# A change to a kernel

A Trainium2 kernel in raw Bass. Each change is traced through the code before it is run; then its result is given, and at the end why.

## The inputs

From the reference program:

~~~python
kernel_name = 'mk_xattn_ffn_d2_seqx_r4_55fe3f'
~~~

The reference program's inputs, by name, type and shape:

~~~text
x: float32 [4, 1024, 256]
ctx_1024: float32 [4, 64, 256]
mask_Bx1xSxS2_ik0: int32 [4, 1, 1024, 64]
L0_xattn_Wq: float32 [256, 256]
L0_xattn_bq: float32 [256]
L0_xattn_Wk: float32 [256, 256]
L0_xattn_bk: float32 [256]
L0_xattn_Wv: float32 [256, 256]
L0_xattn_bv: float32 [256]
L0_xattn_Wo: float32 [256, 256]
L0_xattn_bo: float32 [256]
L0_ffn_q_w: float32 [256, 256]
L0_ffn_k_w: float32 [256, 256]
L0_ffn_v_w: float32 [256, 256]
L0_ffn_out_w: float32 [256, 256]
L0_ffn_gate_w: float32 [256, 256]
L0_ffn_gate_b: float32 [256]
L0_ffn_scale_w: float32 [16, 16]
L0_ffn_n1_g: float32 [256]
L0_ffn_n1_b: float32 [256]
L0_ffn_n2_g: float32 [256]
L0_ffn_n2_b: float32 [256]
L0_ffn_moe_gate_w: float32 [256, 8]
L0_ffn_moe_gate_b: float32 [8]
L0_ffn_w1: float32 [8, 256, 512]
L0_ffn_b1: float32 [8, 512]
L0_ffn_ln_g: float32 [8, 512]
L0_ffn_ln_b: float32 [8, 512]
L0_ffn_w2: float32 [8, 512, 256]
L0_ffn_b2: float32 [8, 256]
L0_ffn_res_scale: float32 [8]
L1_xattn_Wq: float32 [256, 256]
L1_xattn_bq: float32 [256]
L1_xattn_Wk: float32 [256, 256]
L1_xattn_bk: float32 [256]
L1_xattn_Wv: float32 [256, 256]
L1_xattn_bv: float32 [256]
L1_xattn_Wo: float32 [256, 256]
L1_xattn_bo: float32 [256]
L1_ffn_Wg: float32 [8, 256]
L1_ffn_W1: float32 [8, 512, 256]
L1_ffn_W2: float32 [8, 256, 512]
L1_ffn_W3: float32 [8, 512, 256]
~~~

## The kernel

This version passes the check below. Parts that the changes do not touch are left out, as marked.

~~~python
import concourse.bass as bass
from concourse import mybir
from contextlib import ExitStack
fp32 = mybir.dt.float32
bf16 = mybir.dt.bfloat16
i32 = mybir.dt.int32
u32 = mybir.dt.uint32
ALU = mybir.AluOpType
ACT = mybir.ActivationFunctionType
X = mybir.AxisListType.X
ds = bass.ds
P = 128
B, S, D = 4, 1024, 256
SC = 64
H = 16
DK = D // H
HALVES = D // P
TOKENS = B * S
TILES = TOKENS // P
CT = 4
CW = CT * P
CHUNKS = TOKENS // CW
HH = H // HALVES
# ... lines 24 to 26 left out
class Kit:
    def __init__(self, nc, ctx, prefix):
        self.nc, self.ctx, self.prefix = nc, ctx, prefix
# ... lines 30 to 36 left out
            def _(pool):
                first = 0
                for i, number in enumerate(self.numbers):
                    if i + 1 == len(self.numbers) or self.numbers[i + 1] != number + 1:
                        pool.sem_clear(range(self.numbers[first], number + 1))
                        first = i + 1
    def sb(self, name, shape, dt=fp32):
        return self.ctx.enter_context(self.nc.sbuf_tensor(self.prefix + name, shape, dt))
    def ps(self, name, shape):
        return self.ctx.enter_context(self.nc.psum_tensor(self.prefix + name, shape, fp32))
    def sem(self, name):
        semaphore = self.ctx.enter_context(self.nc.semaphore(self.prefix + name))
        self.numbers.append(semaphore.num)
        return semaphore
def bc(ap, axis, shape):
    return ap.unsqueeze(axis).broadcast_to(shape)
# ... lines 53 to 57 left out
class Context:
    def __init__(self, kit, w):
        self.w, self.loaded, self.issued = w, kit.sem("loaded"), False
        self.x_rest_loaded = None
        self.wts = kit.sb("wts", [P, 4, HALVES, D])
        self.ctxT = kit.sb("ctxT", [P, HALVES, B, 2, SC])
        self.bqk, self.bv, self.bo = kit.sb("bqk", [P, 2, HALVES]), kit.sb("bv", [P, D]), kit.sb("bo", [P, D])
    def issue(self, sp):
        w = self.w
        loads = [(self.wts[:], w["wts"].rearrange("f (k p) n -> p f k n", p=P))]
        loads += [(self.ctxT[:, k, :, twice, :], w["ctxT"][k * P:(k + 1) * P]) for twice in range(2) for k in range(HALVES)]
        loads += [(self.bqk[:], w["bqk"]), (self.bv[:], w["bv"].partition_broadcast(P)),
                  (self.bo[:], w["bo"].partition_broadcast(P))]
# ... lines 71 to 77 stand in the diff
    with ExitStack() as ctx:
        kit = Kit(nc, ctx, name + "_")
        sb, ps, sem = kit.sb, kit.ps, kit.sem
        kblk = sb("kblk", [P, B, HALVES, HH, SC])
        vblk = sb("vblk", [P, B, H // 2, 2, DK])
        if masked:
# ... lines 84 to 86 left out
            fillT = sb("fillT", [P, TOKENS], bf16)
            identrep = sb("identrep", [P, HH, SC], bf16)
        kbias = sb("kbias", [P, HALVES, HH])
        stats, mv = sb("stats", [P, 2, CT, 6]), sb("mv", [P, 2, CT, 2])
# ... lines 91 to 97 stand in the diff
        pT = sb("pT", [P, H // 2, CW])
# ... lines 99 to 104 stand in the diff
        mask_loaded, filled, identb_made, kbias_made = sem("mask_loaded"), sem("filled"), sem("identb_made"), sem("kbias_made")
        k_psum, kblk_made, v_psum, v_cleared, v_made = sem("k_psum"), sem("kblk_made"), sem("v_psum"), sem("v_cleared"), sem("v_made")
        v_banks = [cols[:, 2 + b // 2, b % 2 * D:(b % 2 + 1) * D] for b in range(B)]
        stats_done, ln_stats, var_done, rstd_ready = sem("stats_done"), sem("ln_stats"), sem("var_done"), sem("rstd_ready")
        xn_ready, xnT_psum, xnT_ready = sem("xn_ready"), sem("xnT_psum"), sem("xnT_ready")
        q_psum, qT_ready, bo_added = sem("q_psum"), sem("qT_ready"), sem("bo_added")
        rows_ready, max_done, mT_psum, mT_ready = sem("rows_ready"), sem("max_done"), sem("mT_psum"), sem("mT_ready")
        cols_ready, exp_ready, shapes_made, max_copied = sem("cols_ready"), sem("exp_ready"), sem("shapes_made"), sem("max_copied")
# ... lines 113 to 122 stand in the diff
                    sp.dma_start(mask_i[:], mask.rearrange("(t p) k -> p t k", p=P)).then_inc(mask_loaded, 16)
            @block.vector
            def _(dve):
                def place_values():
                    dve.wait_ge(v_cleared, 1)
                    for b in range(B):
                        dve.wait_ge(v_psum, 2 * (b // 2) + 2)
                        for a in range(2):
                            part = slice(SC * a, SC * (a + 1))
# ... lines 132 to 134 left out
                def place_key_bias():
                    dve.wait_ge(context.loaded, context.count)
                    nc.vector.tensor_tensor(kbias[:], bc(bqk[:, 1], 2, [P, HALVES, HH]), bc(headmask[:], 1, [P, HALVES, HH]),
                                            ALU.mult).then_inc(kbias_made, 1)
                def place_fill():
                    if masked:
                        nc.vector.tensor_copy(identb[:], ident[:]).then_inc(identb_made, 1)
                        for r in range(2):
                            part = slice(SC * r, SC * (r + 1))
                            nc.vector.tensor_copy(identrep[part], bc(ident[part, part], 1, [SC, HH, SC])).then_inc(identb_made, 1)
                        dve.wait_ge(mask_loaded, 16)
                        nc.vector.tensor_scalar(fill2[:, :, 0], mask_i[:], 0.0, FILL, ALU.is_equal, ALU.mult).then_inc(filled, 1)
                def moments(c):
# ... lines 148 to 158 left out
                def normalize_x(c):
# ... lines 160 to 178 left out
                def invert(c):
                    dve.wait_ge(den_psum, c + 1)
                    if c >= 1:
                        dve.wait_ge(spread_psum, c)
                    nc.vector.reciprocal(rden[:], front[:, 0, 0:P]).then_inc(rden_ready, 1)
                def normalize_o(c):
# ... lines 185 to 187 left out
                    nc.vector.tensor_tensor(split(oS[:]), split(oS[:]), front[:].rearrange("p r (h x) -> p h r x", h=HALVES),
                                            ALU.mult).then_inc(oT_ready, 1)
                def add_residual(c):
                    dve.wait_ge(bo_added, c + 1)
                    for bank in range(2):
                        dve.wait_ge(y_psum, 2 * c + bank + 1)
                        xs = x_sb[:, ds(CT * c + 2 * bank, 2), :]
                        nc.vector.tensor_tensor(xs, front[:, bank].rearrange("p (t d) -> p t d", t=2), xs,
                                                ALU.add).then_inc(y_added, 1)
                def attend(c):
                    if c >= 1:
                        invert(c - 1)
                    if c + 1 < CHUNKS:
                        maximum(c + 1, 0)
                    if c >= 1:
                        normalize_o(c - 1)
                    for t in (1, 2):
                        if c + 1 < CHUNKS:
                            maximum(c + 1, t)
                    if c >= 1:
# ... lines 208 to 226 stand in the diff
                normalize_o(CHUNKS - 1)
                add_residual(CHUNKS - 1)
            @block.gpsimd
            def _(pool):
                def make_rstd(c):
                    par = c % 2
                    pool.wait_ge(ln_stats, CT * (c + 1))
                    nc.gpsimd.tensor_tensor(var[:, par], mv[:, par, :, 1], eps_pow[:, 0], ALU.add).then_inc(var_done, 1)
                    pool.wait_ge(var_done, c + 1)
                    if c >= 2:
                        pool.wait_ge(xn_ready, CT * (c - 1))
                    nc.gpsimd.tensor_tensor(rstd[:, par], var[:, par], eps_pow[:, 1], ALU.pow).then_inc(rstd_ready, 1)
                def add_output_bias(c):
                    pool.wait_ge(xn_ready, CT * (c + 1))
                    xs = x_sb[:, CT * c:CT * (c + 1)]
                    nc.gpsimd.tensor_tensor(xs, xs, bc(bo[:], 1, [P, CT, D]), ALU.add).then_inc(bo_added, 1)
                def make_selector():
                    nc.gpsimd.memset(sel[:], 0.0).then_inc(shapes_made, 1)
                    for g in range(4):
                        pool.wait_ge(shapes_made, g + 1)
                        nc.gpsimd.affine_select(out=sel[:], in_=sel[:], compare_op=ALU.not_equal, fill=-1.0,
                                                base=-(32 * g + HH * (g // 2) + 2 * (g % 2)),
                                                pattern=[[-4, HALVES], [-1, 2], [0, SC]], channel_multiplier=1).then_inc(shapes_made, 1)
                def make_shares():
                    nc.gpsimd.memset(share[:], 0.0).then_inc(shapes_made, 1)
                    for a in range(2):
                        pool.wait_ge(shapes_made, 6 + a)
                        part = share[SC * a:SC * (a + 1)].rearrange("p j (b h) -> p j b h", b=2)
                        nc.gpsimd.affine_select(out=part, in_=part, compare_op=ALU.not_equal, fill=1.0, base=-a,
                                                pattern=[[-2, H // 2], [0, 2], [1, H]], channel_multiplier=0).then_inc(shapes_made, 1)
                    pool.wait_ge(shapes_made, 8)
                def make_spread():
                    nc.gpsimd.memset(spread[:], 0.0).then_inc(shapes_made, 1)
                    for r in range(2):
                        for j in range(2):
                            pool.wait_ge(shapes_made, 9 + 2 * r + j)
                            nc.gpsimd.affine_select(out=spread[:, j], in_=spread[:, j], compare_op=ALU.not_equal, fill=1.0,
# ... lines 264 to 271 stand in the diff
                        pool.wait_ge(shapes_made, 5)
                    if c == 3:
                        make_shares()
                    if c == 4:
                        make_spread()
                pool.wait_ge(context.loaded, context.count)
# ... lines 278 to 280 left out
            def _(act):
                def evacuate_xnT(c):
                    act.wait_ge(xnT_psum, c + 1)
                    if c >= 2:
                        act.wait_ge(q_psum, 2 * (c - 1))
# ... lines 286 to 292 stand in the diff
                    nc.scalar.activation(spread_out, cols[:, half, 0:B * SC].rearrange("p (b k) -> p b k", b=B), ACT.Identity,
                                         bias=kbias[:, half, h:h + 1], scale=headmask[:, h:h + 1]).then_inc(kblk_made, 1)
                def evacuate_fillT(c):
                    act.wait_ge(fill_psum, c + 1)
                    nc.scalar.activation(fillT[:, CW * c:CW * (c + 1)], cols[:, c % 4], ACT.Copy).then_inc(fillT_ready, 1)
                def exponential(c, half):
# ... lines 299 to 302 left out
                    for part in range(2):
                        nc.scalar.activation(pT[:, 4 * half + 2 * part:4 * half + 2 * part + 2], cols[:, 2 * part:2 * part + 2],
                                             ACT.Exp, scale=SCALE).then_inc(exp_ready, 1)
# ... lines 306 to 309 left out
                        act.wait_ge(o_psum, HALVES * c + half + 1)
                        nc.scalar.activation(oS[:, half], front[:, half], ACT.Copy).then_inc(oS_ready, 1)
                def evacuate_mT(c):
                    act.wait_ge(mT_psum, c + 1)
# ... lines 314 to 323 stand in the diff
                        evacuate_qT(c, half)
                    if c < 4:
                        act.wait_ge(k_psum, HALVES)
                        for n in range(4 * c, 4 * (c + 1)):
                            place_keys(n // HH, n % HH)
# ... lines 329 to 342 left out
            def _(pe):
                def transpose_xn(c):
                    pe.wait_ge(xn_ready, CT * (c + 1))
# ... lines 346 to 351 left out
                    last.then_inc(xnT_psum, 1)
                def project_q(c):
                    pe.wait_ge(xnT_ready, c + 1)
                    for half in range(HALVES):
                        if c >= 1:
                            pe.wait_ge(qT_ready, 2 * c + half - 1)
# ... lines 358 to 367 left out
                def scores(c, t):
# ... lines 369 to 371 left out
                    tokens = slice(n * P, (n + 1) * P)
                    if masked:
                        pe.wait_ge(fillT_ready, c + 1)
                        for r in range(2):
                            part = slice(SC * r, SC * (r + 1))
                            nc.tensor.matmul(rows[:, r], fillT[part, tokens], identrep[part], start=True, stop=False)
# ... lines 378 to 384 stand in the diff
                def transpose_max(c):
                    pe.wait_ge(max_copied, CT * (c + 1))
                    if c >= 1:
                        pe.wait_ge(exp_ready, 4 * c)
                    elif masked:
                        pe.wait_ge(fillT_ready, CHUNKS)
                    for t in range(CT):
                        last = nc.tensor.matmul(cols[:, 0, t * P:(t + 1) * P], mxr[c % 2][:, t], ident[:],
                                                start=True, stop=True)
                    last.then_inc(mT_psum, 1)
                def weights_of(c, half):
# ... lines 396 to 399 left out
                    tokens = slice(c * CW, (c + 1) * CW)
                    if masked:
                        for g in (0, 2, 1, 3):
                            part = slice(SC * (g // 2), SC * (g // 2 + 1))
# ... lines 404 to 410 stand in the diff
                        last = nc.tensor.matmul(cols[:, g], sel[part, half], mT[part], start=False, stop=True)
                    last.then_inc(cols_ready, 1)
                def weigh_values(c):
                    if c >= 1:
# ... lines 415 to 428 left out
                def spread_inverses(c):
                    pe.wait_ge(oS_ready, 2 * (c + 1))
                    pe.wait_ge(rden_ready, c + 1)
                    for half in range(HALVES):
                        for j in range(2):
                            for r in range(2):
                                part = slice(SC * r, SC * (r + 1))
# ... lines 436 to 467 left out
                pe.wait_ge(context.loaded, context.count)
                for half in range(HALVES):
                    for k in range(HALVES):
                        last = nc.tensor.matmul(cols[:, half, 0:B * SC], wts[:, 1, k, half * P:(half + 1) * P],
                                                ctxT[:, k, :, 0, :], start=(k == 0), stop=(k == HALVES - 1))
                    last.then_inc(k_psum, 1)
                for b in range(B):
                    for k in range(HALVES):
# ... lines 476 to 486 stand in the diff
                pe.wait_ge(shapes_made, 13)
                if masked:
                    pe.wait_ge(identb_made, 3)
# ... lines 490 to 497 stand in the diff
                denominators(CHUNKS - 1)
                spread_inverses(CHUNKS - 1)
                project_out(CHUNKS - 1)
# ... lines 501 to 509 left out
def self_attention(nc, x_sb, src_sb, attn, ident, eps_pow, w, q_parts, k_parts, v_dram, m_dram):
# ... lines 511 to 519 left out
    LOW, HIGH = slice(0, PAIRED), slice(PAIRED, GH)
# ... lines 521 to 541 left out
        proj, kit = Kit(nc, ctx, "sp_"), Kit(nc, ctx, "sa_")
        sb, ps, sem = kit.sb, kit.ps, kit.sem
# ... lines 544 to 548 left out
        qT, th, qrest, krest = halves(e[1], 0), halves(e[1], 1), halves(e[2], 0), halves(e[2], 1)
        swcol = proj.sb("swcol", [P, HALVES])
        swblk = proj.sb("swblk", [P, HALVES, P])
        stats, mv = proj.sb("stats", [P, CT, 6]), proj.sb("mv", [P, CT, 2])
        var, rstd = proj.sb("var", [P, CT]), proj.sb("rstd", [P, CT])
# ... lines 554 to 571 left out
        loaded, vt_ones, blk_made = proj.sem("loaded"), proj.sem("vt_ones"), proj.sem("blk_made")
        stats_done, ln_stats, var_done, rstd_ready = (proj.sem("stats_done"), proj.sem("ln_stats"), proj.sem("var_done"),
                                                      proj.sem("rstd_ready"))
        xn_ready, xnT_psum, srcT_ready = proj.sem("xn_ready"), proj.sem("xnT_psum"), proj.sem("srcT_ready")
        v_psum, v_ready, q_psum, k_psum, z_psum = (proj.sem("v_psum"), proj.sem("v_ready"), proj.sem("q_psum"),
                                                   proj.sem("k_psum"), proj.sem("z_psum"))
        qT_ready, th_ready, q_scaled = proj.sem("qT_ready"), proj.sem("th_ready"), proj.sem("q_scaled")
# ... lines 579 to 684 left out
                def make_rstd(c):
                    pool.wait_ge(ln_stats, CT * (c + 1))
                    nc.gpsimd.tensor_tensor(var[:], mv[:, :, 1], eps_pow[:, 0], ALU.add).then_inc(var_done, 1)
                    pool.wait_ge(var_done, c + 1)
                    if c >= 1:
                        pool.wait_ge(xn_ready, CT * c)
                    nc.gpsimd.tensor_tensor(rstd[:], var[:], eps_pow[:, 1], ALU.pow).then_inc(rstd_ready, 1)
                    pool.wait_ge(rstd_ready, c + 1)
# ... lines 693 to 761 left out
                def maximum(a, k):
                    head, t, half, use = k // (2 * CT), k // 2 % CT, k % 2, a_use(a, k)
                    dve.wait_ge(a_filled, use + 1)
                    nc.vector.tensor_reduce(mhalf[a % 2][:, half, head:head + PAIRED + 1:PAIRED, t], aps[a_slot(use)][:], axis=X,
                                            op=ALU.max).then_inc(a_used, 1)
# ... lines 767 to 789 left out
                def normalize_x(c):
                    dve.wait_ge(rstd_ready, c + 1)
                    dve.wait_ge(ln_stats, CT * (c + 1))
                    for t in range(CT):
                        nc.vector.tensor_scalar(src_sb[:, CT * c + t], x_sb[:, CT * c + t], mv[:, t, 0:1], rstd[:, t:t + 1],
                                                ALU.subtract, ALU.mult).then_inc(xn_ready, 1)
# ... lines 796 to 1087 left out
REGION = TOKENS + P
MT = TILES + E8 - 1
# ... lines 1090 to 1093 left out
        kit = Kit(nc, ctx, "ao_")
        src_sb, ident = src_rows[:, :, 0:D], k["ident"]
        mark, before, slot_i, tile_expert, tile_row = (routing[n] for n in ("mark", "before", "slot_i", "tile_expert", "tile_row"))
        TABLE, CONSTANTS = E8 + 1, 6
        sb, ps, sem = kit.sb, kit.ps, kit.sem
# ... lines 1099 to 1110 left out
        expert, shift = sb("expert", [1, MT]), sb("shift", [1, MT])
# ... lines 1112 to 1115 left out
        stats, mv = ([sb(f"{n}{i}", [P, CT, k]) for i in range(2)] for n, k in (("stats", 6), ("mv", 2)))
        var, rstd = ([sb(f"{n}{i}", [P, CT]) for i in range(2)] for n in ("var", "rstd"))
# ... lines 1118 to 1120 left out
        gate_loaded, loaded, cleared = sem("gate_loaded"), sem("loaded"), sem("cleared")
# ... lines 1122 to 1125 left out
        stats_done, ln_stats, var_done, rstd_ready = sem("stats_done"), sem("ln_stats"), sem("var_done"), sem("rstd_ready")
# ... lines 1127 to 1170 left out
                def invert(c):
                    par = c % 2
                    pool.wait_ge(ln_stats, CT * (c + 1))
                    if c >= 2:
                        pool.wait_ge(yn_ready, CT * (c - 1))
                    nc.gpsimd.tensor_tensor(var[par][:], mv[par][:, :, 1], eps_pow[:, 0], ALU.add).then_inc(var_done, 1)
                    pool.wait_ge(var_done, c + 1)
                    nc.gpsimd.tensor_tensor(rstd[par][:], var[par][:], eps_pow[:, 1], ALU.pow).then_inc(rstd_ready, 1)
# ... lines 1179 to 1414 left out
def expert_tiles(nc, ident, eps_pow, w, ew, tile_expert, tile_row, gathered_in, moe_out, y_stored):
    U, AHEAD, LOADED, KEPT = 4, 3, 6, len(y_stored)
    with ExitStack() as ctx:
        kit = Kit(nc, ctx, "ex_")
        sb, ps, sem = kit.sb, kit.ps, kit.sem
# ... lines 1420 to 1425 left out
        stats, mv = sb("stats", [P, 2, 6]), sb("mv", [P, 2, 2])
        var, rstd = sb("var", [P, 2]), sb("rstd", [P, 2])
# ... lines 1428 to 1433 left out
        xT_psum, xT_ready, h_psum, hb_ready, stats_done, ln_stats = (sem("xT_psum"), sem("xT_ready"), sem("h_psum"),
                                                                     sem("hb_ready"), sem("stats_done"), sem("ln_stats"))
        token_kept = sem("token_kept")
        var_done, rstd_ready, hn_ready = sem("var_done"), sem("rstd_ready"), sem("hn_ready")
# ... lines 1438 to 1444 left out
        with nc.Block() as block:
# ... lines 1446 to 1543 left out
                def finish(k, j):
                    e = expert(dve, k)
                    dve.wait_ge(y_psum, k + 1)
                    dve.wait_ge(xb_ready, k + 3)
                    nc.vector.scalar_tensor_tensor(out=xb[k % KEPT][:], in0=yps[j % 2][:, 0:D], scalar=ew["rs"][:, ds(e, 1)],
                                                   in1=xb[k % KEPT][:], op0=ALU.mult, op1=ALU.add).then_inc(y_ready, 1)
# ... lines 1550 to 1568 left out
            def _(pool):
                def make_rstd(k, j):
                    par = slice(j % 2, j % 2 + 1)
                    pool.wait_ge(ln_stats, k + 1)
                    nc.gpsimd.tensor_tensor(var[:, par], mv[:, j % 2, 1:2], eps_pow[:, 0, 0:1], ALU.add).then_inc(var_done, 1)
                    pool.wait_ge(var_done, k + 1)
                    nc.gpsimd.tensor_tensor(rstd[:, par], var[:, par], eps_pow[:, 1, 0:1], ALU.pow).then_inc(rstd_ready, 1)
# ... lines 1576 to 1591 left out
                def scatter(k, j):
                    pool.wait_ge(y_ready, k + 3)
                    pool.indirect_dma_start(out=moe_out, out_offset=bass.IndirectOffsetOnAxis(ap=token[k % KEPT][:, 0:1], axis=0),
# ... lines 1595 to 1598 left out
                add_b2(0, 0, 0)
                for k in range(AHEAD):
                    make_rstd(k, k)
# ... lines 1602 to 1700 stand in the diff
                trif=sb("trif", [P, P]), tri=sb("tri", [P, P], bf16), ones=sb("ones", [P, P], bf16))
def make_constants(nc, kit, k, load):
    made = kit.sem("constants_made")
    with nc.Block() as block:
        @block.sync
        def _(sp):
            load(sp)
# ... lines 1708 to 1735 left out
        context.x_rest_loaded = rest_loaded
# ... lines 1737 to 1740 left out
def self_attention_moe(nc, kit, x_sb, k, w, make_next_context, next_layer):
# ... lines 1742 to 1745 left out
    gathered_in = nc.dram_tensor("expert_in", (E8 * REGION + (E8 - 1) * P, ROW), fp32, kind="Internal").ap()
    moe_out = nc.dram_tensor("moe_out", (TOKENS + (2 * E8 - 1) * P, D), fp32, kind="Internal").ap()
    ident, eps_pow = k["ident"], k["eps_pow"]
    w = dict(w, headmask=k["headmask"])
    with ExitStack() as ctx:
        own = Kit(nc, ctx, "sm_")
        src_rows = own.sb("src", [P, TILES, ROW])
        src_sb = src_rows[:, :, 0:D]
        wsum = own.sb("wsum", [P, TILES])
        with ExitStack() as ctx2:
# ... lines 1756 to 1761 left out
            routing = dict(mark=sb("mark", [P, TILES, E8], bf16), before=sb("before", [P, TILES + 1, E8], bf16),
                           slot_i=sb("slot_i", [P, TILES], i32),
                           tile_expert=sb("tile_expert", [1, MT], i32), tile_row=sb("tile_row", [1, MT], i32),
                           scattered=kit.sem("tokens_scattered"))
            y_stored = [kit.sem(f"rows_stored{i}") for i in range(6)]
# ... lines 1767 to 1770 left out
            def issue(sp, loads, semaphore):
                for dst, source in loads:
                    sp.dma_start(dst, source).then_inc(semaphore, 16)
                return 16 * len(loads)
            def load_vectors(sp):
                ew["b_count"] = issue(sp, [(ew["b1"][:].rearrange("p e f -> p (e f)"), w["b1"].partition_broadcast(P)),
                                          (ew["b2"][:].rearrange("p e f -> p (e f)"), w["b2"].partition_broadcast(P)),
                                          (ew["g"][:], w["ln_g"]), (ew["bt"][:], w["ln_b"]),
                                          (ew["rs"][:], w["res_scale"].partition_broadcast(P))], ew["b_loaded"])
            def load_w1(sp):
                ew["w_count"] = issue(sp, [(ew["w1"][:, half], w["w1"][:, half * P:(half + 1) * P, :].rearrange("e p f -> p e f"))
                                          for half in range(HALVES)], ew["w_loaded"])
            def load_w2(sp, f):
                ew["w_count"] += issue(sp, [(ew["w2"][:, f], w["w2"][:, f * P:(f + 1) * P, :].rearrange("e p d -> p e d"))],
                                       ew["w_loaded"])
# ... lines 1786 to 1794 stand in the diff
def token_scores(nc, x_sb, ident, eps_pow, w, sc, sc_rows, xn_dram, out):
    with ExitStack() as ctx:
        kit = Kit(nc, ctx, "ts_")
        sb, ps, sem = kit.sb, kit.ps, kit.sem
        turnstile = sem("turnstile")
        wg = sb("wg", [P, HALVES, E8])
        stats, mv = [sb(f"stats{i}", [P, CT, 6]) for i in range(2)], [sb(f"mv{i}", [P, CT, 2]) for i in range(2)]
        var, rstd = sb("var", [P, 2, CT]), sb("rstd", [P, 2, CT])
        xn = [sb(f"xn{i}", [P, CT, D]) for i in range(2)]
# ... lines 1804 to 1808 left out
        loaded, x_stored = sem("loaded"), sem("x_stored")
        xn_stored, spread = [sem(f"xn_stored{i}") for i in range(2)], sem("spread")
        stats_done, ln_stats, var_done, rstd_ready = sem("stats_done"), sem("ln_stats"), sem("var_done"), sem("rstd_ready")
        xn_ready, xnT_psum, xnT_ready, s_psum, s_ready = (sem("xn_ready"), sem("xnT_psum"), sem("xnT_ready"), sem("s_psum"),
# ... lines 1813 to 1817 left out
        with nc.Block() as block:
            @block.sync
            def _(sp):
                sp.dma_start(wg[:], w["Wg"].rearrange("(k p) e -> p k e", p=P)).then_inc(loaded, 16)
                sp.dma_start(out.rearrange("(t p) d -> p t d", p=P), x_sb[:]).then_inc(x_stored, 16)
# ... lines 1823 to 1841 left out
                def moments(c, par):
                    if later(c, 2):
                        dve.wait_ge(xn_ready, CT * (c - 1))
                    for t in range(CT):
                        nc.vector.bn_stats(stats[par][:, t], x_sb[:, ds(CT * c + t, 1), :]).then_inc(stats_done, 1)
                    passed(dve, stats_done, CT * (c + 1), turnstile)
                    for t in range(CT):
                        nc.vector.bn_aggr(mv[par][:, t], stats[par][:, t]).then_inc(ln_stats, 1)
# ... lines 1850 to 1863 left out
            def _(pool):
                def body(i, par, c, more):
                    pool.wait_ge(ln_stats, CT * (c + 1))
                    nc.gpsimd.tensor_tensor(var[:, par], mv[par][:, :, 1], eps_pow[:, 0], ALU.add).then_inc(var_done, 1)
                    pool.wait_ge(var_done, c + 1)
                    nc.gpsimd.tensor_tensor(rstd[:, par], var[:, par], eps_pow[:, 1], ALU.pow).then_inc(rstd_ready, 1)
                turns(pool, body)
# ... lines 1871 to 1911 left out
def choose_tokens(nc, k, sc, sc_rows, idx, wt, load_experts, gather):
    STEPS, TRIED, EARLY = 15, 3, 3
    LOW, HIGH = 32, CAP // 32
    with ExitStack() as ctx:
        kit = Kit(nc, ctx, "ct_")
        sb, sem = kit.sb, kit.sem
# ... lines 1918 to 1920 left out
        digits, shift, tries = (sb(n, [P, STEPS, TRIED], i32) for n in ("digits", "shift", "tries"))
        lane, same = sb("lane", [P, P], i32), sb("same", [P, P], bf16)
        trineg, mask, onesf = sb("trineg", [P, P], bf16), sb("mask", [P, 2 * E8, TILES]), sb("onesf", [P, P])
# ... lines 1924 to 1943 left out
        step, made, lane_made, same_ready = sem("step"), sem("made"), sem("lane_made"), sem("same_ready")
# ... lines 1945 to 1952 left out
            def _(sp):
                load_experts(sp)
# ... lines 1955 to 2144 left out
        kit = Kit(nc, ctx, "sw_")
        sb, ps, sem = kit.sb, kit.ps, kit.sem
# ... lines 2147 to 2163 left out
            def _(sp):
                for e in range(E8 - 3):
                    sp.wait_ge(y_psum, CAPT * (e + 1))
                    load(sp, e + 3, e % 3)
# ... lines 2168 to 2298 left out
def decoder(nc, a, out):
    with ExitStack() as ctx:
        kit = Kit(nc, ctx, "x_")
        x_sb = kit.sb("x", [P, TILES, D])
        of = lambda layer: {name[len(layer):]: ap for name, ap in a.items() if name.startswith(layer)}
        k = allocate_constants(kit)
        context = lambda layer, ctx: Context(Kit(nc, ctx, f"c{layer}_"), dict(of(f"L{layer}_xattn_"), ctxT=a["ctxT"]))
        with ExitStack() as ctx2:
            first = context(0, ctx2)
# ... lines 2308 to 2314 stand in the diff
    import concourse.bacc as bacc
    from concourse.bass_utils import run_bass_kernel_spmd
    def take(name):
        return np.asarray(inputs[name])
    def columns(v):
        return v.reshape(2, 128).T
    arrays = {"x": take("x").reshape(4096, 256), "ctxT": take("ctx_1024").transpose(2, 0, 1),
              "mask": take("mask_Bx1xSxS2_ik0").reshape(4096, 64)}
# ... lines 2323 to 2351 left out
~~~

## The check

Each version is built for the chip and then run in the instruction-level simulator with its race detector on. The run must end, and the outputs must be finite and agree with the reference within bounds. A version can fail by a data race, a semaphore race, a deadlock, NaN or inf, wrong values, a read of memory that it has not written, or a refusal by the build. The simulator fills memory that was never written with NaN and refuses most reads of bytes that still belong to an earlier tile.

## Change 1, to the kernel above

~~~diff
--- before.py
+++ after.py
@@ -71,7 +71,7 @@
         for dst, source in loads:
             sp.dma_start(dst, source).then_inc(self.loaded, 16)
         self.issued, self.count = True, 16 * len(loads)
-def cross_attention(nc, x_sb, k_, context, mask, name):
+def cross_attention(nc, x_sb, k_, context, mask, name, combine=None):
     ident, eps_pow, headmask = k_["ident"], k_["eps_pow"], k_["headmask"]
     masked, rest_loaded = mask is not None, context.x_rest_loaded
     wts, ctxT, bqk, bv, bo = context.wts, context.ctxT, context.bqk, context.bv, context.bo
@@ -91,7 +91,7 @@
         var, rstd = sb("var", [P, 2, CT]), sb("rstd", [P, 2, CT])
         xn = sb("xn", [P, 2, CT, D])
         xnT = [sb(f"xnT{i}", [P, HALVES, CW]) for i in range(2)]
-        qT = sb("qT", [P, HALVES, TOKENS])
+        qT = sb("qT", [P, CHUNKS, HALVES, CW])
         sel = sb("sel", [P, HALVES, 2, SC])
         mx, mxr = sb("mx", [P, CT, H]), [sb(f"mxr{i}", [P, CT, HH, H]) for i in range(2)]
         mT = sb("mT", [P, CW])
@@ -99,6 +99,17 @@
         share, spread = sb("share", [P, H // 2, 2 * H]), sb("spread", [P, 2, HALVES, HH, DK])
         oS = sb("oS", [P, HALVES, CW])
         rden = sb("rden", [P, P])
+        if combine:
+            src_sb, wsum, moe_out, n2_g = combine
+            n2g, shift, xshift = sb("n2g", [P, D]), sb("shift", [P, 2, CT]), sb("xshift", [P, 2, CT])
+            zstats, zmv = sb("zstats", [P, 2, CT, 6]), sb("zmv", [P, 2, CT, 2])
+            zvar, zrstd = sb("zvar", [P, 2, CT]), sb("zrstd", [P, 2, CT])
+            yg = [qT[:, c].rearrange("p h (a d) -> p (h a) d", d=D) for c in range(CHUNKS)]
+            z = [pT[:, 2 * i:2 * i + 2].rearrange("p j (a d) -> p (j a) d", d=D) for i in range(4)]
+            g_loaded, y_loaded = sem("g_loaded"), [sem(f"y_loaded{c}") for c in range(CHUNKS)]
+            z_ready, zstats_done, z_stats = sem("z_ready"), sem("zstats_done"), sem("z_stats")
+            zvar_done, zrstd_ready, shift_ready = sem("zvar_done"), sem("zrstd_ready"), sem("shift_ready")
+            zn_ready, zg_ready, x_done, xshift_ready = sem("zn_ready"), sem("zg_ready"), sem("x_done"), sem("xshift_ready")
         front = ps("front", [P, HALVES, CW])
         rows = ps("rows", [P, HALVES, CW])
         cols = ps("cols", [P, 4, CW])
@@ -113,10 +124,17 @@
         o_psum, oS_ready, den_psum, rden_ready = sem("o_psum"), sem("oS_ready"), sem("den_psum"), sem("rden_ready")
         spread_psum, oT_ready = sem("spread_psum"), sem("oT_ready")
         y_psum, y_added, fill_psum, fillT_ready = sem("y_psum"), sem("y_added"), sem("fill_psum"), sem("fillT_ready")
-        q_banks = [rows[:, half] for half in range(HALVES)]
+        q_banks = [(cols if combine else rows)[:, half] for half in range(HALVES)]
         with nc.Block() as block:
             @block.sync
             def _(sp):
+                if combine:
+                    for c in range(CHUNKS):
+                        sp.dma_start(yg[c], moe_out[CW * c:CW * (c + 1)].rearrange("(t p) d -> p t d", p=P)).then_inc(y_loaded[c], 16)
+                        if c == 1:
+                            sp.dma_start(n2g[:], n2_g.partition_broadcast(P)).then_inc(g_loaded, 16)
+                        if c == 2:
+                            context.issue(sp)
                 if not context.issued:
                     context.issue(sp)
                 if masked:
@@ -208,19 +226,76 @@
                         add_residual(c - 1)
                     if c + 1 < CHUNKS:
                         maximum(c + 1, 3)
-                moments(0)
-                moments(1)
-                place_key_bias()
-                for c in range(CHUNKS):
-                    normalize_x(c)
-                    if c == 0:
-                        place_values()
-                    if c + 2 < CHUNKS:
-                        moments(c + 2)
-                    if c == 1:
-                        place_fill()
-                for t in range(CT):
-                    maximum(0, t)
+                def weighted_sum(c):
+                    par = c % 2
+                    dve.wait_ge(y_loaded[c], 16)
+                    for t in range(CT):
+                        nc.vector.scalar_tensor_tensor(out=z[c % 4][:, t], in0=yg[c][:, t], scalar=wsum[:, CT * c + t:CT * c + t + 1],
+                                                       in1=src_sb[:, CT * c + t], op0=ALU.mult, op1=ALU.add).then_inc(z_ready, 1)
+                    for t in range(CT):
+                        dve.wait_ge(z_ready, CT * c + t + 1)
+                        nc.vector.bn_stats(zstats[:, par, t], z[c % 4][:, t]).then_inc(zstats_done, 1)
+                    if c >= 2:
+                        dve.wait_ge(zvar_done, c - 1)
+                    for t in range(CT):
+                        dve.wait_ge(zstats_done, CT * c + t + 1)
+                        nc.vector.bn_aggr(zmv[:, par, t], zstats[:, par, t]).then_inc(z_stats, 1)
+                def make_shift(c):
+                    par = c % 2
+                    dve.wait_ge(zrstd_ready, c + 1)
+                    dve.wait_ge(z_stats, CT * (c + 1))
+                    if c >= 2:
+                        dve.wait_ge(zn_ready, CT * (c - 1))
+                    nc.vector.scalar_tensor_tensor(out=shift[:, par], in0=zmv[:, par, :, 0], scalar=-1.0, in1=zrstd[:, par],
+                                                   op0=ALU.mult, op1=ALU.mult).then_inc(shift_ready, 1)
+                    dve.wait_ge(shift_ready, c + 1)
+                def add_experts(c):
+                    xs = x_sb[:, CT * c:CT * (c + 1), :]
+                    dve.wait_ge(zg_ready, c + 1)
+                    nc.vector.tensor_tensor(xs, xs, z[c % 4], ALU.add).then_inc(x_done, 1)
+                    dve.wait_ge(x_done, c + 1)
+                def make_x_shift(c):
+                    par = c % 2
+                    dve.wait_ge(rstd_ready, c + 1)
+                    dve.wait_ge(ln_stats, CT * (c + 1))
+                    if c >= 2:
+                        dve.wait_ge(xn_ready, CT * (c - 1))
+                    nc.vector.scalar_tensor_tensor(out=xshift[:, par], in0=mv[:, par, :, 0], scalar=-1.0, in1=rstd[:, par],
+                                                   op0=ALU.mult, op1=ALU.mult).then_inc(xshift_ready, 1)
+                    dve.wait_ge(xshift_ready, c + 1)
+                if combine:
+                    weighted_sum(0)
+                    weighted_sum(1)
+                    for step in range(CHUNKS + 2):
+                        if step < CHUNKS:
+                            make_shift(step)
+                        if step + 2 < CHUNKS:
+                            weighted_sum(step + 2)
+                        if 1 <= step <= CHUNKS:
+                            add_experts(step - 1)
+                            moments(step - 1)
+                        if step >= 2:
+                            make_x_shift(step - 2)
+                        if step == 2:
+                            place_key_bias()
+                        if step == 4:
+                            place_values()
+                        if step >= 6:
+                            maximum(0, step - 6)
+                else:
+                    moments(0)
+                    moments(1)
+                    place_key_bias()
+                    for c in range(CHUNKS):
+                        normalize_x(c)
+                        if c == 0:
+                            place_values()
+                        if c + 2 < CHUNKS:
+                            moments(c + 2)
+                        if c == 1:
+                            place_fill()
+                    for t in range(CT):
+                        maximum(0, t)
                 for c in range(CHUNKS):
                     attend(c)
                 invert(CHUNKS - 1)
@@ -264,8 +339,37 @@
                                                     base=-(SC * r + 32 * j), pattern=[[-HH, HALVES], [-1, HH], [0, DK]],
                                                     channel_multiplier=1).then_inc(shapes_made, 1)
                     pool.wait_ge(shapes_made, 13)
+                def invert(c):
+                    par = c % 2
+                    pool.wait_ge(z_stats, CT * (c + 1))
+                    nc.gpsimd.tensor_tensor(zvar[:, par], zmv[:, par, :, 1], eps_pow[:, 0], ALU.add).then_inc(zvar_done, 1)
+                    pool.wait_ge(zvar_done, c + 1)
+                    if c >= 2:
+                        pool.wait_ge(zn_ready, CT * (c - 1))
+                    nc.gpsimd.tensor_tensor(zrstd[:, par], zvar[:, par], eps_pow[:, 1], ALU.pow).then_inc(zrstd_ready, 1)
+                    pool.wait_ge(zrstd_ready, c + 1)
+                def scale(c):
+                    pool.wait_ge(zn_ready, CT * (c + 1))
+                    nc.gpsimd.tensor_tensor(z[c % 4], z[c % 4], bc(n2g[:], 1, [P, CT, D]), ALU.mult).then_inc(zg_ready, 1)
+                    pool.wait_ge(zg_ready, c + 1)
                 nc.gpsimd.memset(vblk[:], 0.0).then_inc(v_cleared, 1)
-                for c in range(CHUNKS):
+                if combine:
+                    pool.wait_ge(v_cleared, 1)
+                    make_selector()
+                    pool.wait_ge(shapes_made, 5)
+                    invert(0)
+                    pool.wait_ge(g_loaded, 16)
+                    for step in range(CHUNKS + 1):
+                        if step + 1 < CHUNKS:
+                            invert(step + 1)
+                        if step < CHUNKS:
+                            scale(step)
+                        if step >= 1:
+                            make_rstd(step - 1)
+                            pool.wait_ge(rstd_ready, step)
+                    make_shares()
+                    make_spread()
+                for c in range(0 if combine else CHUNKS):
                     make_rstd(c)
                     if c == 2:
                         make_selector()
@@ -286,7 +390,7 @@
                     nc.scalar.activation(xnT[c % 2][:], front[:], ACT.Copy).then_inc(xnT_ready, 1)
                 def evacuate_qT(c, half):
                     act.wait_ge(q_psum, 2 * c + half + 1)
-                    nc.scalar.activation(qT[:, half, CW * c:CW * (c + 1)], q_banks[half], ACT.Identity,
+                    nc.scalar.activation(qT[:, c, half], q_banks[half], ACT.Identity,
                                          bias=bqk[:, 0, half:half + 1]).then_inc(qT_ready, 1)
                 def place_keys(half, h):
                     spread_out = kblk[:, :, half, h]
@@ -314,10 +418,47 @@
                     if c >= 1:
                         act.wait_ge(cols_ready, HALVES * c)
                     nc.scalar.activation(mT[:], cols[:, 0], ACT.Copy).then_inc(mT_ready, 1)
-                evacuate_xnT(0)
-                act.wait_ge(context.loaded, context.count)
-                act.wait_ge(kbias_made, 1)
-                for c in range(CHUNKS):
+                def normalize_z(c):
+                    par = c % 2
+                    act.wait_ge(shift_ready, c + 1)
+                    act.wait_ge(zrstd_ready, c + 1)
+                    act.wait_ge(z_ready, CT * (c + 1))
+                    for t in range(CT):
+                        nc.scalar.activation(z[c % 4][:, t], z[c % 4][:, t], ACT.Identity, bias=shift[:, par, t:t + 1],
+                                             scale=zrstd[:, par, t:t + 1]).then_inc(zn_ready, 1)
+                def normalize_rows(c):
+                    par = c % 2
+                    act.wait_ge(xshift_ready, c + 1)
+                    act.wait_ge(rstd_ready, c + 1)
+                    act.wait_ge(x_done, c + 1)
+                    if c >= 2:
+                        act.wait_ge(xnT_psum, c - 1)
+                    for t in range(CT):
+                        nc.scalar.activation(xn[:, par, t], x_sb[:, CT * c + t], ACT.Identity, bias=xshift[:, par, t:t + 1],
+                                             scale=rstd[:, par, t:t + 1]).then_inc(xn_ready, 1)
+                if combine:
+                    for step in range(CHUNKS + 4):
+                        if step < CHUNKS:
+                            normalize_z(step)
+                        if step == 2:
+                            act.wait_ge(kbias_made, 1)
+                        if 2 <= step < 4:
+                            act.wait_ge(k_psum, step - 1)
+                            for h in range(HH):
+                                place_keys(step - 2, h)
+                        if 3 <= step < CHUNKS + 3:
+                            evacuate_xnT(step - 3)
+                        if 2 <= step < CHUNKS + 2:
+                            normalize_rows(step - 2)
+                        if step >= 4:
+                            for half in range(HALVES):
+                                evacuate_qT(step - 4, half)
+                    act.wait_ge(x_done, CHUNKS)
+                else:
+                    evacuate_xnT(0)
+                    act.wait_ge(context.loaded, context.count)
+                    act.wait_ge(kbias_made, 1)
+                for c in range(0 if combine else CHUNKS):
                     if c + 1 < CHUNKS:
                         evacuate_xnT(c + 1)
                     for half in range(HALVES):
@@ -378,7 +519,7 @@
                     for half in range(HALVES):
                         for r in range(2):
                             part = slice(SC * r, SC * (r + 1))
-                            last = nc.tensor.matmul(rows[:, r, half * D:(half + 1) * D], qT[part, half, tokens],
+                            last = nc.tensor.matmul(rows[:, r, half * D:(half + 1) * D], qT[part, c, half, t * P:(t + 1) * P],
                                                     kblk[part, c // 2, half, CT * r:CT * (r + 1)],
                                                     start=not masked, stop=(not masked or half == 1))
                     last.then_inc(rows_ready, 1)
@@ -404,7 +545,7 @@
                             nc.tensor.matmul(cols[:, g], identrep[part, 0:2], fillT[part, tokens], start=True, stop=False)
                     for g in range(4):
                         part = slice(32 * g, 32 * (g + 1))
-                        nc.tensor.matmul(cols[:, g], kblk[part, c // 2, half, 2 * g:2 * g + 2], qT[part, half, tokens],
+                        nc.tensor.matmul(cols[:, g], kblk[part, c // 2, half, 2 * g:2 * g + 2], qT[part, c, half],
                                          start=not masked, stop=False)
                     for g in range(4):
                         part = slice(32 * g, 32 * (g + 1))
@@ -476,11 +617,21 @@
                         last = nc.tensor.matmul(v_banks[b], ctxT[:, k, b, :, :], wts[:, 2, k, :], start=(k == 0),
                                                 stop=(k == HALVES - 1))
                     last.then_inc(v_psum, 1)
-                transpose_xn(0)
-                for c in range(CHUNKS):
-                    if c + 1 < CHUNKS:
-                        transpose_xn(c + 1)
-                    project_q(c)
+                if combine:
+                    for c in range(CHUNKS):
+                        transpose_xn(c)
+                        if c == 0:
+                            pe.wait_ge(kblk_made, H)
+                        project_q(c)
+                        if 1 <= c <= CT:
+                            pe.wait_ge(qT_ready, HALVES)
+                            scores(0, c - 1)
+                else:
+                    transpose_xn(0)
+                    for c in range(CHUNKS):
+                        if c + 1 < CHUNKS:
+                            transpose_xn(c + 1)
+                        project_q(c)
                 pe.wait_ge(qT_ready, 2 * CHUNKS)
                 pe.wait_ge(kblk_made, H)
                 pe.wait_ge(v_made, 2 * B)
@@ -490,8 +641,9 @@
                     pe.wait_ge(filled, 2)
                     for c in range(CHUNKS):
                         transpose_fill(c)
-                for t in range(CT):
-                    scores(0, t)
+                if not combine:
+                    for t in range(CT):
+                        scores(0, t)
                 for c in range(CHUNKS):
                     attend(c)
                 weigh_values(CHUNKS - 1)
@@ -1602,99 +1754,6 @@
                 turns(pool, body)
                 for k in range(MT - 2, MT):
                     scatter(k, k % U)
-def combine_experts(nc, x_sb, src_sb, eps_pow, w, wsum, moe_out, load_next):
-    BUFFERS = 4
-    with ExitStack() as ctx:
-        kit = Kit(nc, ctx, "co_")
-        sb, sem = kit.sb, kit.sem
-        n2g = sb("n2g", [P, D])
-        yg = sb("yg", [P, TILES, D])
-        z = [sb(f"z{i}", [P, CT, D]) for i in range(BUFFERS)]
-        stats, mv = ([sb(f"{n}{i}", [P, CT, k]) for i in range(2)] for n, k in (("stats", 6), ("mv", 2)))
-        var, rstd, shift = ([sb(f"{n}{i}", [P, CT]) for i in range(2)] for n in ("var", "rstd", "shift"))
-        loaded, z_ready, stats_done, ln_stats = sem("loaded"), sem("z_ready"), sem("stats_done"), sem("ln_stats")
-        y_loaded = [sem(f"y_loaded{c}") for c in range(CHUNKS)]
-        var_done, rstd_ready, shift_ready = sem("var_done"), sem("rstd_ready"), sem("shift_ready")
-        zn_ready, zg_ready, x_done = sem("zn_ready"), sem("zg_ready"), sem("x_done")
-        with nc.Block() as block:
-            @block.sync
-            def _(sp):
-                for c in range(CHUNKS):
-                    sp.dma_start(yg[:, CT * c:CT * (c + 1)], moe_out[CW * c:CW * (c + 1)].rearrange("(t p) d -> p t d", p=P)
-                                 ).then_inc(y_loaded[c], 16)
-                    if c == 1:
-                        sp.dma_start(n2g[:], w["n2_g"].partition_broadcast(P)).then_inc(loaded, 16)
-                load_next(sp)
-            @block.gpsimd
-            def _(pool):
-                def invert(c):
-                    par = c % 2
-                    pool.wait_ge(ln_stats, CT * (c + 1))
-                    nc.gpsimd.tensor_tensor(var[par][:], mv[par][:, :, 1], eps_pow[:, 0], ALU.add).then_inc(var_done, 1)
-                    pool.wait_ge(var_done, c + 1)
-                    if c >= 2:
-                        pool.wait_ge(zn_ready, CT * (c - 1))
-                    nc.gpsimd.tensor_tensor(rstd[par][:], var[par][:], eps_pow[:, 1], ALU.pow).then_inc(rstd_ready, 1)
-                def scale(c):
-                    zs = z[c % BUFFERS]
-                    pool.wait_ge(zn_ready, CT * (c + 1))
-                    nc.gpsimd.tensor_tensor(zs[:], zs[:], bc(n2g[:], 1, [P, CT, D]), ALU.mult).then_inc(zg_ready, 1)
-                invert(0)
-                pool.wait_ge(loaded, 16)
-                for c in range(CHUNKS):
-                    if c + 1 < CHUNKS:
-                        invert(c + 1)
-                    scale(c)
-            @block.scalar
-            def _(act):
-                for c in range(CHUNKS):
-                    zs, par = z[c % BUFFERS], c % 2
-                    act.wait_ge(shift_ready, c + 1)
-                    act.wait_ge(rstd_ready, c + 1)
-                    act.wait_ge(z_ready, CT * (c + 1))
-                    for t in range(CT):
-                        nc.scalar.activation(zs[:, t], zs[:, t], ACT.Identity, bias=shift[par][:, t:t + 1],
-                                             scale=rstd[par][:, t:t + 1]).then_inc(zn_ready, 1)
-            @block.vector
-            def _(dve):
-                def moments(c):
-                    zs, par = z[c % BUFFERS], c % 2
-                    dve.wait_ge(y_loaded[c], 16)
-                    for t in range(CT):
-                        nc.vector.scalar_tensor_tensor(out=zs[:, t], in0=yg[:, CT * c + t],
-                                                       scalar=wsum[:, CT * c + t:CT * c + t + 1], in1=src_sb[:, CT * c + t],
-                                                       op0=ALU.mult, op1=ALU.add).then_inc(z_ready, 1)
-                    for t in range(CT):
-                        dve.wait_ge(z_ready, CT * c + t + 1)
-                        nc.vector.bn_stats(stats[par][:, t], zs[:, t]).then_inc(stats_done, 1)
-                    if c >= 2:
-                        dve.wait_ge(var_done, c - 1)
-                    for t in range(CT):
-                        dve.wait_ge(stats_done, CT * c + t + 1)
-                        nc.vector.bn_aggr(mv[par][:, t], stats[par][:, t]).then_inc(ln_stats, 1)
-                def make_shift(c):
-                    par = c % 2
-                    dve.wait_ge(rstd_ready, c + 1)
-                    dve.wait_ge(ln_stats, CT * (c + 1))
-                    if c >= 2:
-                        dve.wait_ge(zn_ready, CT * (c - 1))
-                    nc.vector.scalar_tensor_tensor(out=shift[par][:], in0=mv[par][:, :, 0], scalar=-1.0, in1=rstd[par][:],
-                                                   op0=ALU.mult, op1=ALU.mult).then_inc(shift_ready, 1)
-                    dve.wait_ge(shift_ready, c + 1)
-                def finish(c):
-                    xs = x_sb[:, CT * c:CT * (c + 1), :]
-                    dve.wait_ge(zg_ready, c + 1)
-                    nc.vector.tensor_tensor(xs, xs, z[c % BUFFERS][:], ALU.add).then_inc(x_done, 1)
-                    dve.wait_ge(x_done, c + 1)
-                moments(0)
-                moments(1)
-                for c in range(CHUNKS):
-                    make_shift(c)
-                    if c + 2 < CHUNKS:
-                        moments(c + 2)
-                    if c >= 1:
-                        finish(c - 1)
-                finish(CHUNKS - 1)
 def allocate_constants(kit):
     sb = kit.sb
     return dict(ident=sb("ident", [P, P]), eps_pow=sb("eps_pow", [P, 2, CT]), headmask=sb("headmask", [P, HH]),
@@ -1786,9 +1845,7 @@
             attention_out(nc, src_rows, attn, k, eps_pow, w, logits, top, topi, routing, wsum, gathered_in, load_vectors, load_w1,
                           load_w2)
             expert_tiles(nc, ident, eps_pow, w, ew, routing["tile_expert"], routing["tile_row"], gathered_in, moe_out, y_stored)
-        next_context = make_next_context(ctx)
-        combine_experts(nc, x_sb, src_sb, eps_pow, w, wsum, moe_out, next_context.issue)
-        next_layer(next_context)
+        next_layer(make_next_context(ctx), (src_sb, wsum, moe_out, w["n2_g"]))
 CAP = TOKENS // E8
 CAPT = CAP // P
 NV = 5
@@ -2308,7 +2365,7 @@
             make_constants(nc, kit, k, lambda sp: load_inputs(sp, kit, x_sb, a["x"], first))
             cross_attention(nc, x_sb, k, first, a["mask"], "xa0")
         self_attention_moe(nc, kit, x_sb, k, of("L0_ffn_"), lambda ctx2: context(1, ctx2),
-                           lambda second: cross_attention(nc, x_sb, k, second, None, "xa1"))
+                           lambda second, combine: cross_attention(nc, x_sb, k, second, None, "xa1", combine))
         token_choice_moe(nc, x_sb, k, of("L1_ffn_"), out)
 def kernel(**inputs):
     import numpy as np
~~~

### Trace

1. Hunks in order.
 - `cross_attention` gains `combine`. `qT` becomes [P, CHUNKS, HALVES, CW], the same bytes.
 - New tiles: n2g, shift, xshift, zstats, zmv, zvar, zrstd. New views: `yg[c]` over qT and `z[i]` over pT. 19 new semaphores.
 - `q_banks` moves from `rows` to cols banks 0 and 1 when combining. SP loads moe_out into `yg`, and n2g and the context weights between those loads.
 - DVE: weighted_sum, make_shift, add_experts, make_x_shift and a ten-step schedule. Pool: invert, scale and a nine-step schedule.
 - ACT: normalize_z, normalize_rows and a twelve-step schedule. PE: transpose, project and early scores in one loop.
 - `combine_experts` goes, and the caller passes a tuple.

2. Shapes and space. `pT[:, 2*i:2*i+2]` is [P,2,512]; splitting 512 into a=2, d=256 gives strides 512 and 256, which merge into four rows of 256. i=3 takes pT rows 6 and 7 of 8. `yg[7]` is qT[:,7], 1024 elements, merged likewise. New SBUF is n2g at 1 KiB plus under 1 KiB of statistics, while yg, z and the other old combine tiles vanish. `context.count` is set in the SP body, traced before the vector body reads it. Nothing here is refused.

3. Does a view outlive its bytes' first use? ACT writes `qT[:, c, half]` in evacuate_qT(c), after `q_psum`, which follows xn_ready, hence `act.wait_ge(x_done, c + 1)`. DVE counted that after `z_ready` of chunk c, which it had waited for, so the reads of yg[c] and its DMA are over. For pT, ACT executes `act.wait_ge(x_done, CHUNKS)` before any exponential, and x_done 8 is the last read of z. Closed.

4. Rotation of z. weighted_sum(4) writes z[0] at DVE step 2. add_experts(0) ran in step 1 and ended with `dve.wait_ge(x_done, c + 1)`. weighted_sum(7) at step 5 follows add_experts(3) at step 4. In-place normalize_z waits on shift_ready, issued after `dve.wait_ge(z_stats, CT * (c + 1))`, so bn_stats has read z. Pool scale waits zn_ready 4(c+1), and DVE waits zg_ready c+1. Ordered.

5. Two-deep statistics.
 - zmv[par] for c=2: make_shift(0) finished at step 0 and `dve.wait_ge(zvar_done, c - 1)` covers Pool. zrstd[0] rewritten by invert(2) waits zn_ready 4, which follows shift_ready 1. zvar is protected by the zrstd_ready wait.
 - mv[0] rewritten by moments(2) in step 3: the internal waits of moments are left out, but make_x_shift(0) in step 2 waited rstd_ready 1, ln_stats 4 and xshift_ready 1. Both readers and the old bn_aggr are complete without them.
 - rstd and xshift are rewritten only after xn_ready 4(c-1); xn[par] after xnT_psum c-1. Pool waits rstd_ready before reusing var. All closed.

6. PSUM banks. k uses cols 0 and 1, v uses cols 2 and 3. project_q(0) now writes cols 0: does it meet place_keys still reading? `pe.wait_ge(kblk_made, H)` at c=0 demands all 16 key copies. Later, project_q(c) waits qT_ready 2c+half-1: for (1,0) that is 1, bank 0 emptied; for (1,1), 2. DVE's place_values reads cols 2 and 3, which q never touches. Before attend, PE waits qT_ready 16 and v_made 8, so transpose_max into cols 0 is safe. The Trainium skill's PSUM page says different engines must not share bank and quadrant at once; here they do not.

7. Early scores. scores(0,0) runs at PE c=1 after qT_ready 2, reading chunk 0 and kblk. It writes rows, free of q now. Its slot wait is left out; the strict case to test is scores(0,t) waiting for max_done t.

8. Deadlock trace, start. DVE step 0: make_shift(0) needs invert(0), which precedes Pool's loop and needs only weighted_sum(0). DVE step 1: zg_ready 1 from Pool step 0. DVE step 2: make_shift(2) needs invert(2) at Pool step 1; make_x_shift(0) needs rstd_ready 1 at Pool step 1, fed by moments(0) at DVE step 1. ACT step 2 waits kbias_made, given in DVE step 2 after context loads that SP issues independently, then k_psum. It then does normalize_rows(0). ACT step 3 evacuates xnT(0), transposed by PE from xn_ready 4.

9. Middle. Under the strict case PE stops at c=2 in scores(0,1) until maximum(0,0), DVE step 6. What must DVE reach first? make_shift(6) needs Pool invert(6) at step 5, add_experts(5) needs normalize_z(5) at ACT step 5. That follows ACT step 4: evacuate_xnT(1) from PE c=1, and evacuate_qT(0) from PE c=0. make_x_shift(4) needs xn_ready 12, ACT step 4, and rstd_ready 5, Pool step 5. None depends on PE past the stop. maximum(0,0) needs rows_ready 1, given at c=1. It releases.

10. Later stops. DVE step 7 needs normalize_z(6) at ACT step 6; ACT step 5 needs transpose_xn(2), made before the stop. maximum(0,1) needs project_q(2): xnT_ready 3 and qT_ready 4, both ACT step 5. DVE step 8 needs normalize_z(7) after ACT step 6, whose evacuate_xnT(3) needs PE past max_done 1, already given. DVE step 9 needs xn_ready 24 from ACT step 7, behind evacuate_xnT(4), released by max_done 2 from step 7. maximum(0,3) needs PE c=4: xnT_ready 5 and qT_ready 8, ACT step 7. The remaining PE transpose_xn(5) needs max_done 3 at most, from step 8. No cycle appears.

11. Counts at the end. ACT steps 0 to 11 give evacuate_qT(0..7), 16 increments; xn_ready 32; kblk_made 16; Pool selector 5, shares to 8, spread to 13, matching PE's wait. v_cleared has one increment. DVE steps 6 to 9 give maximum(0,0..3) once each, and PE skips the later copy.

12. Residual and removed block. add_output_bias waits xn_ready 4(c+1), issued by ACT after x_done c+1 and after moments(c), so the x_sb writes are ordered. bqk on ACT is covered through kbias_made, which DVE gives after context.loaded. The removed block's own loads started right after expert_tiles, as these do. src_sb and wsum remain allocated by `own`. ACT takes [P,1] scale and bias in SBUF, which the Trainium skill's ScalarE page permits; the Pool operands are all SBUF.

13. No fault was found. The riskiest access is ACT overwriting qT, where moe_out rows lay, closed by `act.wait_ge(x_done, c + 1)` ahead of xn_ready. The remaining doubt lies in left-out bodies of scores, maximum and moments. The forecast is a pass.

Verdict before the run: it passes the check (chance of passing: 86 in 100).

### Result

The version passed the check. It also gave the right result on a Trainium2 chip.

## Why change 1 passed

A near version deadlocked:

~~~text
DeadlockException: Deadlock detected!
simulate(): machine quiescent with 8 timeline(s) still parked — deadlock:
  Core 0: ACT waits for DVE, DVE waits for PE, PE waits for ACT.
  Core 0: ACT is stuck at I-23616 (EventSemaphore, just before kernel.py:427): xa1_shift_ready (Sem110) is 7 and must be >= 8. DVE I-22986 (TensorScalarPtr, kernel.py:249) would add 1, but comes 3 instructions after I-22980, where DVE is stuck.
  Core 0: DVE is stuck at I-22980 (TensorReduce, kernel.py:193): xa1_rows_ready (Sem185) is 0 and must be >= 1. PE I-23904 (Matmult, kernel.py:522) would add 1, but comes 8 instructions after I-23894, where PE is stuck; 31 more instructions would add to it.
[cut]
~~~

From that version to this one:

~~~diff
--- before.py
+++ after.py
@@ -624,7 +624,7 @@
                             pe.wait_ge(kblk_made, H)
                         project_q(c)
-                        if c >= CHUNKS - CT:
+                        if 1 <= c <= CT:
                             pe.wait_ge(qT_ready, HALVES)
-                            scores(0, c - (CHUNKS - CT))
+                            scores(0, c - 1)
                 else:
                     transpose_xn(0)
~~~

The weakest place is a wait ring between three engines. DVE runs `maximum(0, step - 6)` from step 6, so `maximum(0, 0)` stands ahead of `make_shift(7)` in step 7. ACT runs `normalize_z(7)` at the head of its step 7, ahead of `evacuate_xnT(4)`. The scores that feed the first maximum must therefore not need chunk 4.

`if 1 <= c <= CT:` with `scores(0, c - 1)` ensures this. `scores(0, 0)` follows `project_q(1)`, which needs `evacuate_xnT(1)` and both banks of `evacuate_qT(0)`, all within ACT step 4.

The near version issued `scores(0, 0)` at c = 4, after `project_q(4)`. The message shows ACT wanting `xa1_shift_ready` 8 at 7, and DVE wanting `xa1_rows_ready` 1 at 0, 3 instructions before the shift. PE is stuck 8 instructions before the matmul that would raise `xa1_rows_ready` to 1, which is the last of `scores(0, 0)`; its own wait is cut, but it is likely the one for `xnT_ready` 5, which `evacuate_xnT(4)` would give. The rule, from the code and the message, is that each engine takes its waits in program order.

The later scores also fit: `scores(0, 3)` follows `project_q(4)`, whose ACT work needs shift 8, and DVE gives that in step 7, before `maximum(0, 3)` in step 9.

The trace in hindsight. The forecast was right. Steps 9 and 10 decided it: they run DVE, ACT and PE against each other and find that `maximum(0,0)` needs only the `rows_ready` given at c = 1, and that each later PE stop is released by an earlier DVE step. 

Step 7 assumed the strict slot wait because part of `scores` is left out, and step 13 left the bodies of `scores`, `maximum` and `moments` open. The passing run settles that the waits in those bodies close no ring and leave no race that the check reports; the chip's right result is separate evidence. The trace never tried the later placement of the scores that the near version shows to deadlock.

To carry over. When work is moved into an interleaved multi-engine start-up, take the first consumer on each engine and check that its producer needs nothing which that engine issues only later; here, scores before `maximum(0, 0)` must not need `make_shift(7)`.
